# A change to a kernel

A Trainium2 kernel in raw Bass. Each change is traced through the code before it is run; then its result is given, and at the end why.

## The inputs

From the reference program:

~~~python
kernel_name = 'mk_adj_preln_d1_adj_r2_1d6a3f'
_drawn_inputs = setup_inputs
def setup_inputs(seed: int=0):
    np.random.seed(seed)
    _w = jnp.asarray
    def _rec_inputs():
        import jax
        import jax.numpy as jnp
        _gk = jax.random.key(seed)
        x = 0.0002141 + 1 * jax.random.normal(jax.random.fold_in(_gk, 1), (8192, 64), jnp.float32)
        _a = jax.random.bernoulli(jax.random.fold_in(_gk, 2), 0.000976562, (8192, 8192))
        _a = jnp.logical_or(_a, jnp.eye(8192, dtype=bool))
        _af = _a.astype(jnp.float32)
        _af = _af * jax.random.uniform(jax.random.fold_in(_gk, 3), (8192, 8192), jnp.float32, 0.05, 1)
        adj = _af
        return (x, adj)
    x, adj = _rec_inputs()
    def _L0_gnn_setup():
        import jax, jax.numpy as jnp
        import numpy as np
        N = 6144
        D_IN = 64
        D_OUT = 64
        BN_EPS = 1e-05
        LEAKY_SLOPE = 0.01
        def _normalize_adj(A):
            n = A.shape[0]
            idx = jnp.arange(n)
            A = A.at[idx, idx].add(1.0)
            d = jax.lax.rsqrt(A.sum(axis=1))
            return d[:, None] * A * d[None, :]
        key = jax.random.key(seed)
        k_h, k_w, k_b, k_a = jax.random.split(key, 4)
        H = jax.random.normal(k_h, (N, D_IN), dtype=jnp.float32)
        W = jax.random.normal(k_w, (D_IN, D_OUT), dtype=jnp.float32) * (1.0 / np.sqrt(D_IN))
        b = jax.random.normal(k_b, (D_OUT,), dtype=jnp.float32) * 0.01
        gamma = jnp.ones((D_OUT,), dtype=jnp.float32)
        beta = jnp.zeros((D_OUT,), dtype=jnp.float32)
        A = jax.random.uniform(k_a, (N, N), dtype=jnp.float32)
        return {'H': H, 'W': W, 'b': b, 'gamma': gamma, 'beta': beta, 'A': A}
    _L0_gnn_all = _L0_gnn_setup()
    _L0_gnn_in = {k: v for k, v in _L0_gnn_all.items() if k in ('W', 'b', 'gamma', 'beta')}
    del _L0_gnn_all
    return {'x': x, 'adj': adj, 'L0_gnn_W': _L0_gnn_in['W'], 'L0_gnn_b': _L0_gnn_in['b'], 'L0_gnn_gamma': _L0_gnn_in['gamma'], 'L0_gnn_beta': _L0_gnn_in['beta']}
def setup_inputs(seed=0):
    import zlib
    import numpy as np
    out = dict(_drawn_inputs(seed))
    spreads = {'L0_gnn_gamma': (1.0, 0.2), 'L0_gnn_beta': (0.0, 0.1)}
    factors = {'L0_gnn_b': 22.399}
    for name, (base, spread) in spreads.items():
        noise = np.random.default_rng([zlib.crc32(name.encode()), seed]).standard_normal(out[name].shape)
        drawn = base * np.exp(spread * noise) if base else spread * noise
        out[name] = jnp.asarray(drawn.astype(out[name].dtype))
    for name, factor in factors.items():
        out[name] = (out[name] * factor).astype(out[name].dtype)
    return out
~~~

## The kernel

This version passes the check below. Lines that stand in the diff are not repeated here, as marked.

~~~python
from contextlib import ExitStack
import concourse.bass as bass
from concourse import mybir
P = 128
N = 8192
F = 64
# ... lines 7 to 108 stand in the diff
    out_t = out.rearrange("(n p) f -> p n f", p=P)
    NB = N // P
    with ExitStack() as ctx:
        def sb(name, shape, dt=fp32):
            return ctx.enter_context(nc.sbuf_tensor(name, shape, dt))
        def sem(name):
# ... lines 115 to 121 stand in the diff
        lo = sb("lo", [P, RB, TS], fp32r)
        ysplit = sb("ysplit", [P, 2, RB, 2 * F], fp32r)
        closed = sb("closed", [P, TS])
        cst = sb("cst", [P, 2 * P + F])
        ident, half, fold = cst[:, 0:P], cst[:, P:2 * P], cst[:, 2 * P:2 * P + F]
        w2 = sb("w2", [P, 2 * F])
        bias = sb("bias", [P, F])
        gam, bet = sb("gam", [P, 1]), sb("bet", [P, 1])
        junk = sb("junk", [P, RB, TS], bf16)
        rowsum = sb("rowsum", [P, 2, RB, G])
        deg = sb("deg", [P, G, RB])
# ... lines 133 to 155 stand in the diff
        sums_v, sums_a = sem("sums_v"), sem("sums_a")
        diag_ready = sem("diag_ready")
        tp_ready, hi_ready, lo_ready = sem("tp_ready"), sem("hi_ready"), sem("lo_ready")
        used = sem("used")
        y_hi, y_lo = sem("y_hi"), sem("y_lo")
        chain_done = sem("chain_done")
        evacuated, folded, combined = sem("evacuated"), sem("folded"), sem("combined")
        scaled, z_tp, z_stat, z_copied = sem("scaled"), sem("z_tp"), sem("z_stat"), sem("z_copied")
        deg_ready, dinv_ready, y_ready = sem("deg_ready"), sem("dinv_ready"), sem("y_ready")
        v_step, p_step = sem("v_step"), sem("p_step")
        power_set = sem("power_set")
        xc_ready, sq_ready, var_ready, rstd_ready = sem("xc_ready"), sem("sq_ready"), sem("var_ready"), sem("rstd_ready")
        h_ready, ht_tp, ht_ready, x_mm, x_ready = sem("h_ready"), sem("ht_tp"), sem("ht_ready"), sem("x_mm"), sem("x_ready")
        xl_in = sem("xl_in")
        mv_ready, mean_mm, q_ready, var_mm, bnv_ready, bnr_ready, ab_ready = (
# ... lines 171 to 177 stand in the diff
        block = ctx.enter_context(nc.Block())
        @block.sync
        def _(sp):
# ... lines 181 to 197 stand in the diff
                sp.dma_start(out_t[:, CB * t:CB * (t + 1), :],
                             tail_o[:, CB * F * t:CB * F * (t + 1)]).then_inc(out_st, 16)
            sp.wait_ge(out_st, 16 * CH)
        @block.gpsimd
        def _(pool):
            nc.gpsimd.memset(power[:], -0.5).then_inc(power_set, 1)
            pool.wait_ge(power_set, 1)
            seen_groups = [0]
            def scale_group(g):
                pool.wait_ge(deg_ready, g + 1)
                nc.gpsimd.tensor_tensor(dinv[:, g], deg[:, g], power[:, 0:RB], ALU.pow).then_inc(dinv_ready, 1)
                pool.wait_ge(dinv_ready, g + 1)
                pool.wait_ge(x_ready, g // 2 + 1)
                rows = y[:, RB * g:RB * (g + 1), :]
                nc.gpsimd.tensor_tensor(rows, rows, dinv[:, g].unsqueeze(2).to_broadcast([P, RB, F]),
                                        ALU.mult).then_inc(y_ready, 1)
                pool.wait_ge(y_ready, g + 1)
            for n, step in enumerate(steps):
                u = step["use"]
                if u is not None:
                    m, c = u["m"], u["c"]
                    if c == u["g"]:
                        scale_group(c)
                    if m >= 2:
                        pool.wait_ge(used, RB * (m - 1))
                    rows = y[:, RB * c:RB * (c + 1), :]
                    s = ysplit[:, m % 2]
                    nc.gpsimd.tensor_copy(s[:, :, 0:F], rows).then_inc(y_hi, 1)
                    pool.wait_ge(y_hi, m + 1)
                    nc.gpsimd.tensor_tensor(s[:, :, F:2 * F], rows, s[:, :, 0:F].bitcast(fp32),
                                            ALU.subtract).then_inc(y_lo, 1)
                t = prologue(n, 1)
                if t is not None:
                    pool.wait_ge(var_ready, t + 1)
                    nc.gpsimd.tensor_tensor(rstd[:], var[:], power[:], ALU.pow).then_inc(rstd_ready, 1)
            pool.wait_ge(bnv_ready, 1)
            nc.gpsimd.tensor_tensor(fin[:, 3:4], fin[:, 2:3], power[:, 0:1], ALU.pow).then_inc(bnr_ready, 1)
        @block.tensor
        def _(pe):
# ... lines 237 to 243 stand in the diff
                if m >= 1:
# ... lines 245 to 265 stand in the diff
                        pe.wait_ge(combined, k)
                    else:
                        pe.wait_ge(ht_ready, CH)
                    for r in range(RB):
# ... lines 270 to 281 stand in the diff
                    last.then_inc(z_tp, 1)
            pe.wait_ge(const_in, 16)
            u_done = 0
            for n, step in enumerate(steps):
                t = prologue(n, 2)
                if t is not None:
                    pe.wait_ge(h_ready, t + 1)
                    for r in range(RB):
                        last = nc.tensor.transpose(m0[:, P * r:P * (r + 1)],
                                                   xc[:, 2 * r:2 * r + 2, :].rearrange("p b f -> p (b f)"), ident)
                    last.then_inc(ht_tp, 1)
                t = prologue(n, 3)
                if t is not None:
                    if t == 0:
                        pe.wait_ge(w_in, 32)
                    pe.wait_ge(ht_ready, t + 1)
                    if t >= 1:
                        pe.wait_ge(x_ready, t)
                    for r in range(RB):
                        last = nc.tensor.matmul(m1[:, P * r:P * (r + 1)], h_t[:, P * r:P * (r + 1)], w2[:],
                                                start=True, stop=True)
                    last.then_inc(x_mm, 1)
                u = step["use"]
                if u is None:
                    continue
                for j in range(RB):
                    transposes(u, j)
# ... lines 309 to 321 stand in the diff
            pe.wait_ge(q_ready, 1)
            nc.tensor.matmul(m0[:, 0:1], half, fin[:, 1:2], start=True, stop=True).then_inc(var_mm, 1)
            for t in range(CH):
                pe.wait_ge(act_done, t + 1)
                if t >= RB:
                    pe.wait_ge(out_ready, t - RB + 1)
                for r in range(RB):
                    at = CB * F * t + P * r
                    last = nc.tensor.transpose(tp[t % RB][:, P * r:P * (r + 1)], z[:, at:at + P], ident)
                last.then_inc(out_tp, 1)
        @block.scalar
        def _(act):
            act.dma_start(cst[:], consts).then_inc(const_in, 16)
            act.wait_ge(w_zero, 1)
            act.dma_start(w2[0:F, 0:F], w).then_inc(w_in, 16)
            act.dma_start(w2[F:P, F:P], w).then_inc(w_in, 16)
            act.dma_start(bias[:], b.unsqueeze(0).to_broadcast([P, F])).then_inc(small_in, 16)
# ... lines 339 to 358 stand in the diff
                    m = u["m"]
                    for j in range(RB):
                        act.wait_ge(tp_ready, RB * m + j + 1)
# ... lines 362 to 376 stand in the diff
                if t is not None:
                    act.wait_ge(xc_ready, t + 1)
                    nc.scalar.activation(sq, xc, ACT.Square).then_inc(sq_ready, 1)
                t = prologue(n, 2)
                if t is not None:
                    act.wait_ge(ht_tp, t + 1)
                    if t >= 1:
# ... lines 384 to 394 stand in the diff
                nc.scalar.activation(part, part, ACT.Identity, bias=fin[:, 6:7],
                                     scale=fin[:, 5:6]).then_inc(affine, 1)
        @block.vector
        def _(dve):
            nc.vector.memset(w2[:], 0.0).then_inc(w_zero, 1)
            own = [0]
            def link(ins):
# ... lines 402 to 430 stand in the diff
                u = step["use"]
                if u is not None:
                    m = u["m"]
                    for j in range(RB):
                        dve.wait_ge(hi_ready, RB * m + j + 1)
                        if m >= 1:
                            dve.wait_ge(used, RB * (m - 1) + j + 1)
# ... lines 438 to 446 stand in the diff
                    for r in range(RB):
                        at = diag[:, r, P * r:P * (r + 1)]
                        last = nc.vector.tensor_tensor(at, at, ident, ALU.add)
# ... lines 450 to 457 stand in the diff
                    xs = z[:, CB * F * t:CB * F * (t + 1)].rearrange("p (b f) -> p b f", f=F)
                    if t == 0:
                        dve.wait_ge(x_in, 16)
                        dve.wait_ge(const_in, 16)
                        dve.wait_ge(small_in, 80)
                    else:
                        dve.wait_ge(ht_tp, t)
                    link(nc.vector.tensor_reduce(mean[:].unsqueeze(2), xs, AX.X, ALU.add))
                    link(nc.vector.tensor_scalar(mean[:], mean[:], 1.0 / F, None, ALU.mult))
                    nc.vector.tensor_tensor(xc, xs, mean[:].unsqueeze(2).to_broadcast([P, CB, F]),
                                            ALU.subtract).then_inc(xc_ready, 1)
                t = prologue(n, 1)
                if t is not None:
                    dve.wait_ge(sq_ready, t + 1)
                    link(nc.vector.tensor_reduce(var[:].unsqueeze(2), sq, AX.X, ALU.add))
                    nc.vector.tensor_scalar(var[:], var[:], 1.0 / F, LN_EPS, ALU.mult, ALU.add).then_inc(var_ready, 1)
                t = prologue(n, 2)
                if t is not None:
                    dve.wait_ge(rstd_ready, t + 1)
                    link(nc.vector.tensor_scalar(xc, xc, 0.0, None, ALU.max))
                    nc.vector.tensor_tensor(xc, xc, rstd[:].unsqueeze(2).to_broadcast([P, CB, F]),
                                            ALU.mult).then_inc(h_ready, 1)
                t = prologue(n, 3)
                if t is not None:
                    dve.wait_ge(x_mm, t + 1)
                    nc.vector.tensor_tensor(y[:, CB * t:CB * (t + 1), :],
# ... lines 484 to 494 stand in the diff
            dve.wait_ge(mv_ready, 1)
            link(nc.vector.tensor_copy(fin[:, 4:5], m1[:, 0:1]))
            link(nc.vector.tensor_tensor(fin[:, 0:1], mv[:, 0:1], fin[:, 4:5], ALU.subtract))
            link(nc.vector.tensor_tensor(fin[:, 1:2], fin[:, 0:1], fin[:, 0:1], ALU.mult))
            nc.vector.tensor_tensor(fin[:, 1:2], fin[:, 1:2], mv[:, 1:2], ALU.add).then_inc(q_ready, 1)
            dve.wait_ge(var_mm, 1)
            nc.vector.tensor_scalar(fin[:, 2:3], m0[:, 0:1], BN_EPS, None, ALU.add).then_inc(bnv_ready, 1)
            dve.wait_ge(bnr_ready, 1)
            link(nc.vector.tensor_tensor(fin[:, 5:6], fin[:, 3:4], gam[:], ALU.mult))
            link(nc.vector.tensor_tensor(fin[:, 7:8], fin[:, 4:5], fin[:, 5:6], ALU.mult))
            nc.vector.tensor_tensor(fin[:, 6:7], bet[:], fin[:, 7:8], ALU.subtract).then_inc(ab_ready, 1)
            def leaky(t):
                dve.wait_ge(affine, t + 1)
                part = z[:, CB * F * t:CB * F * (t + 1)]
                nc.vector.scalar_tensor_tensor(part, part, SLOPE, part, ALU.mult, ALU.max).then_inc(act_done, 1)
            leaky(0)
            dve.wait_ge(xl_in, 16)
            for t in range(CH):
                if t + 1 < CH:
                    leaky(t + 1)
                dve.wait_ge(out_tp, t + 1)
                span = slice(CB * F * t, CB * F * (t + 1))
                nc.vector.tensor_tensor(tail_o[:, span], tp[t % RB][:], tail_x[:, span],
                                        ALU.add).then_inc(out_ready, 1)
def kernel(x, adj, L0_gnn_W, L0_gnn_b, L0_gnn_gamma, L0_gnn_beta):
    import numpy as np
    import concourse.bacc as bacc
    from concourse.bass_utils import run_bass_kernel_spmd
    eye = np.eye(P, dtype=np.float32)
    same = np.tile(np.eye(F, dtype=np.float32), (2, 1))
    consts = np.concatenate([eye, 0.5 * np.tile(same, (1, 2)), same], axis=1)
    arrays = {"x": x, "adj": adj, "w": L0_gnn_W, "b": L0_gnn_b, "gamma": L0_gnn_gamma, "beta": L0_gnn_beta,
              "consts": consts}
    arrays = {f"{k}_dram": np.ascontiguousarray(v) for k, v in arrays.items()}
    nc = bacc.Bacc("TRN2", target_bir_lowering=False, num_devices=1)
    args = [nc.dram_tensor(k, v.shape, mybir.dt.from_np(v.dtype), kind="ExternalInput").ap()
            for k, v in arrays.items()]
    out = nc.dram_tensor("out_dram", (N, F), mybir.dt.float32, kind="ExternalOutput").ap()
    layer_kernel(nc, *args, out)
    return run_bass_kernel_spmd(nc, [arrays], core_ids=[0]).results[0]["out_dram"]
~~~

## The check

Each version is built for the chip and then run in the instruction-level simulator with its race detector on. The run must end, and the outputs must be finite and agree with the reference within bounds. A version can fail by a data race, a semaphore race, a deadlock, NaN or inf, wrong values, a read of memory that it has not written, or a refusal by the build. The simulator fills memory that was never written with NaN and refuses most reads of bytes that still belong to an earlier tile. The race detector takes semaphore waits and drains, with what follows from them, as order. Queue order serves between TensorE's matmuls and transposes, except in the row-tile case below; on another engine it does not order a compute instruction's write after an earlier compute instruction's read, whatever the distance. It also counts as data races, when nothing orders them, two engines on one PSUM bank and 32-partition quadrant, reads included; two matmuls from different row tiles of one tiling mode into one bank and quadrant; and two Pool instructions in which different Q7 cores both read or both write the same 16 partitions, the cores being counted from each operand's start partition. A wait on an engine's compute instruction covers its earlier compute instructions. Most reads of SBUF or PSUM bytes last written under another tensor's name are refused, padding included.

## Change 1, to the kernel above

~~~diff
--- before.py
+++ after.py
@@ -7,102 +7,135 @@
 TS = 512
 G = N // TS
 RB = TS // P
-RING = 4
+RING = 5
 LAG = 3
-KEEP_FROM = (10, 13)
+BAND = 3
+N_KEEP = (BAND + 1) * BAND
+EARLY = {8: (0, 1), 9: (2, 3)}
+EARLY_TO = 8
+LAST_ROWS = (0, 12, 1, 13, 2, 14, 3, 4, 5, 6, 7, 8, 9, 10, 11)
 CH = 8
 CB = N // P // CH
 LN_EPS = 1e-5
 BN_EPS = 1e-5
 SLOPE = 0.01
 def make_schedule():
+    steps, uses, loads, chains = [], [], [], []
+    count = dict(ring=0, v=0, a=0)
+    arrived = {}
     kept = {}
+    busy = dict(v=0.0, a=0.0)
+    def load(g, c, again=False):
+        if c == g:
+            place = ("diag", 0)
+        elif not again and 0 < c - g <= BAND:
+            place = ("keep", (g % (BAND + 1)) * BAND + c - g - 1)
+        else:
+            place = ("ring", count["ring"] % RING)
+            count["ring"] += 1
+        arrived[place] = arrived.get(place, 0) + 1
+        loads.append(dict(g=g, c=c, place=place, nth=arrived[place], sum=None, use=None))
+        if place[0] != "ring":
+            kept[(g, c)] = loads[-1]
+        return loads[-1]
+    def new_chain(acc):
+        chains.append(dict(acc=acc, uses=[]))
+        return chains[-1]
+    def add_use(ld, chain):
+        u = dict(g=ld["g"], c=ld["c"], chain=chain, load=ld, m=len(uses))
+        uses.append(u)
+        chain["uses"].append(u)
+        ld["use"] = u
+        busy["v"] += 2.4
+        busy["a"] += 1.9
+        return u
+    def summed(ld):
+        now = 2.9 * len(loads)
+        for e in busy:
+            busy[e] = max(busy[e], now - 10)
+        by = "v" if ld["c"] == ld["g"] or busy["v"] + 2.2 <= busy["a"] + 2.45 else "a"
+        busy[by] += 2.2 if by == "v" else 2.45
+        count[by] += 1
+        ld["sum"] = (by, count[by])
+    row_chain = {}
     for g in range(G):
-        for c in range(g + 1, G):
-            if (g, c) >= KEEP_FROM:
-                kept[(g, c)] = len(kept)
-    steps, uses = [], []
-    def use(g, c, chain, src, load):
-        uses.append(dict(g=g, c=c, chain=chain, src=src, load=load, m=len(uses)))
-        return uses[-1]
-    loads = []
-    ring_at = [0]
-    arrived = {}
-    def load(g, c):
-        if c == g:
-            target = ("diag", 0)
-        elif (g, c) in kept:
-            target = ("keep", kept[(g, c)])
-        else:
-            target = ("ring", ring_at[0] % RING)
-            ring_at[0] += 1
-        arrived[target] = arrived.get(target, 0) + 1
-        loads.append(dict(g=g, c=c, target=target, nth=arrived[target]))
-        return loads[-1]
-    diag_load = {}
-    keep_load = {}
-    sums = {"v": 0, "a": 0}
-    for g in range(G):
-        pairs = min(g, G - 1 - g)
+        row_chain[g] = new_chain(g % 2)
+        lower, upper = list(range(g)), list(range(g + 1 + BAND, G)) + list(range(g + 1, min(g + 1 + BAND, G)))
         order = []
-        for i in range(pairs):
-            order += [(i, "a"), (g + 1 + i, "v")]
-        rest = range(2 * g + 1, G) if g < G / 2 else range(pairs, g)
-        order += [(c, "va"[n % 2]) for n, c in enumerate(rest)]
-        lowers = 0
-        for c, by in order:
+        while lower or upper:
+            if len(lower) * (G - 1 - g) >= len(upper) * g and lower:
+                order.append(lower.pop(0))
+            else:
+                order.append(upper.pop(0))
+        extra = []
+        if g >= 1:
+            extra.append((g - 1, g - 1, False, row_chain[g - 1]))
+        if g >= BAND + 1:
+            chain = new_chain((g - 1) % 2)
+            r = g - 1 - BAND
+            extra += [(r, c, False, chain) for c in range(r + 1, r + 1 + BAND)]
+        for r in EARLY.get(g, ()):
+            chain = new_chain((g - 1) % 2)
+            extra += [(r, c, True, chain) for c in range(r + 1 + BAND, EARLY_TO)]
+        first = min(2, g - 1)
+        gap = max(1, (G - 1 - BAND - first) // (len(extra) + 1))
+        lowers = since = 0
+        def do_extra():
+            r, c, again, chain = extra.pop(0)
+            ld = load(r, c, True) if again else kept[(r, c)]
+            steps.append(dict(kind="use", g=r, c=c, load=ld, use=add_use(ld, chain)))
+        for c in order:
+            started = lowers > first or (lowers == first and c < g)
+            if extra and started and (since % gap == 0 or c == g - 1 and extra[0][0:2] == (g - 1, g - 1)):
+                do_extra()
+            since += started
+            while 0 < c - g <= BAND and any(r == g - 1 - BAND for r, *_ in extra):
+                do_extra()
             ld = load(g, c)
-            sums[by] += 1
-            step = dict(kind="tile", g=g, c=c, load=ld, by=by, nth=sums[by], use=None)
-            ld["sum"] = (by, sums[by])
-            if (g, c) in kept:
-                keep_load[(g, c)] = ld
-            steps.append(step)
+            u = None
             if c < g:
-                if lowers == min(2, g - 1):
-                    dl = diag_load[g - 1]
-                    dl["use"] = use(g - 1, g - 1, g - 1, ("diag", 0), dl)
-                    steps.insert(-1, dict(kind="use", g=g - 1, c=g - 1, load=dl, use=dl["use"]))
-                step["use"] = use(g, c, g, ld["target"], ld)
-                ld["use"] = step["use"]
+                u = add_use(ld, row_chain[g])
                 lowers += 1
+            summed(ld)
+            steps.append(dict(kind="tile", g=g, c=c, load=ld, use=u))
+        while extra:
+            do_extra()
         ld = load(g, g)
-        diag_load[g] = ld
-        sums["v"] += 1
-        ld["sum"] = ("v", sums["v"])
-        steps.append(dict(kind="diag", g=g, c=g, load=ld, by="v", nth=sums["v"], use=None))
-    chain = G
-    for g in (0, 14, 1, 13, 2, 12, 3, 11, 4, 10, 5, 6, 7, 8, 9):
-        for n, c in enumerate(range(g + 1, G)):
-            ld = keep_load[(g, c)] if (g, c) in kept else load(g, c)
-            u = use(g, c, chain, ld["target"], ld)
-            ld["use"] = u
-            steps.append(dict(kind="use", g=g, c=c, load=ld, use=u))
-            if g == 0 and n == 1:
-                dl = diag_load[G - 1]
-                u = use(G - 1, G - 1, G - 1, ("diag", 0), dl)
-                dl["use"] = u
-                steps.append(dict(kind="use", g=G - 1, c=G - 1, load=dl, use=u))
-        chain += 1
-    chains = {}
-    for u in uses:
-        chains.setdefault(u["chain"], []).append(u)
-    closes = sorted(chains.values(), key=lambda us: us[-1]["m"])
-    for k, us in enumerate(closes):
-        for u in us:
-            u["first"] = u is us[0]
-            u["last"] = u is us[-1]
-            u["acc"] = u["chain"] % 2
-            u["ends"] = k
-    return steps, uses, loads, [us[-1] for us in closes], len(kept)
+        summed(ld)
+        steps.append(dict(kind="diag", g=g, c=g, load=ld, use=None, sums_a=count["a"]))
+    acc = 0
+    for n, g in enumerate(LAST_ROWS):
+        chain = new_chain(acc)
+        acc = 1 - acc
+        start = (EARLY_TO if g < EARLY_TO - BAND - 1 else g + 1 + BAND) if g < G - 1 - BAND else g + 1
+        for i, c in enumerate(range(start, G)):
+            if n == 0 and i == 2:
+                ld = kept[(G - 1, G - 1)]
+                steps.append(dict(kind="use", g=G - 1, c=G - 1, load=ld, use=add_use(ld, row_chain[G - 1])))
+            ld = kept[(g, c)] if c - g <= BAND else load(g, c, True)
+            steps.append(dict(kind="use", g=g, c=c, load=ld, use=add_use(ld, chain)))
+    chains.sort(key=lambda ch: ch["uses"][-1]["m"])
+    rows = [ch["uses"][0]["g"] for ch in chains]
+    finals = 0
+    for k, ch in enumerate(chains):
+        ch["k"], ch["g"] = k, rows[k]
+        ch["opens"] = rows[k] not in rows[:k]
+        ch["final"] = finals if rows[k] not in rows[k + 1:] else None
+        finals += ch["final"] is not None
+        begins = ch["uses"][0]["m"]
+        before = [o["k"] for o in chains[:k] if o["acc"] == ch["acc"]]
+        assert all(chains[o]["uses"][-1]["m"] < begins for o in before)
+        ch["after"] = max(before, default=None)
+    assert finals == G and len(uses) == G * G
+    return steps, uses, loads, chains
 def layer_kernel(nc, x, adj, w, b, gamma, beta, consts, out):
     fp32, fp32r, bf16 = mybir.dt.float32, mybir.dt.float32r, mybir.dt.bfloat16
     ACT, ALU, AX = mybir.ActivationFunctionType, mybir.AluOpType, mybir.AxisListType
-    steps, uses, loads, closing, n_keep = make_schedule()
+    steps, uses, loads, chains = make_schedule()
     close_at = {}
-    for k, u in enumerate(closing):
+    for ch in chains:
         for stage in range(1, 4):
-            close_at.setdefault(u["m"] + stage, []).append((stage, k))
+            close_at.setdefault(ch["uses"][-1]["m"] + stage, []).append((stage, ch))
     n_uses = len(uses)
     adj_t = adj.rearrange("(g r p) (c k) -> g c p r k", p=P, r=RB, k=TS)
     x_t = x.rearrange("(n p) f -> p n f", p=P)
@@ -115,7 +148,7 @@
             return ctx.enter_context(nc.semaphore(name))
         ring = sb("ring", [P, RING, RB, TS])
         diag = sb("diag", [P, RB, TS])
-        keep = sb("keep", [P, n_keep, RB, TS])
+        keep = sb("keep", [P, N_KEEP, RB, TS])
         y = sb("y", [P, NB, F])
         z = sb("z", [P, NB * F])
         hi = sb("hi", [P, RB, TS], fp32r)
@@ -133,23 +166,23 @@
         dinv = sb("dinv", [P, G, RB])
         power = sb("power", [P, CB])
         mean, var, rstd = sb("mean", [P, CB]), sb("var", [P, CB]), sb("rstd", [P, CB])
-        xc = keep[:, n_keep - 1, 0].rearrange("p (b f) -> p b f", f=F)
-        sq = keep[:, n_keep - 1, 1].rearrange("p (b f) -> p b f", f=F)
+        xc = keep[:, N_KEEP - 1, 0].rearrange("p (b f) -> p b f", f=F)
+        sq = keep[:, N_KEEP - 1, 1].rearrange("p (b f) -> p b f", f=F)
         stats = sb("stats", [P, G, 6])
         mv = sb("mv", [P, 2])
         fin = sb("fin", [P, 8])
         tail_x = keep[:, 0:2].rearrange("p a r k -> p (a r k)")
         tail_o = keep[:, 2:4].rearrange("p a r k -> p (a r k)")
-        h_t = keep[:, n_keep - 1, 2]
+        h_t = keep[:, N_KEEP - 1, 2]
         tp = [ctx.enter_context(nc.psum_tensor(f"tp{j}", [P, TS], fp32)) for j in range(RB)]
         acc = [ctx.enter_context(nc.psum_tensor(f"acc{j}", [P, TS], fp32)) for j in range(2)]
         m0 = ctx.enter_context(nc.psum_tensor("m0", [P, TS], fp32))
         m1 = ctx.enter_context(nc.psum_tensor("m1", [P, TS], fp32))
-        def tile(target):
-            kind, n = target
+        def tile(place):
+            kind, n = place
             return diag[:] if kind == "diag" else (ring if kind == "ring" else keep)[:, n]
         ring_in = [sem(f"ring_in{s}") for s in range(RING)]
-        keep_in = [sem(f"keep_in{s}") for s in range(n_keep)]
+        keep_in = [sem(f"keep_in{s}") for s in range(N_KEEP)]
         diag_in = sem("diag_in")
         x_in, small_in, const_in, w_in = sem("x_in"), sem("small_in"), sem("const_in"), sem("w_in")
         w_zero = sem("w_zero")
@@ -171,7 +204,7 @@
             sem(n) for n in ("mv_ready", "mean_mm", "q_ready", "var_mm", "bnv_ready", "bnr_ready", "ab_ready"))
         affine, act_done, out_tp, out_ready, out_st = sem("affine"), sem("act_done"), sem("out_tp"), sem("out_ready"), sem("out_st")
         def wait_load(eng, ld):
-            kind, n = ld["target"]
+            kind, n = ld["place"]
             eng.wait_ge(diag_in if kind == "diag" else (ring_in if kind == "ring" else keep_in)[n], 16 * ld["nth"])
         def prologue(n, stage):
             return n // 4 if n < 4 * CH and n % 4 == stage else None
@@ -181,17 +214,17 @@
             sp.dma_start(z[:], x_t).then_inc(x_in, 16)
             last = {}
             for ld in loads:
-                before = last.get(ld["target"])
+                before = last.get(ld["place"])
                 if before is not None:
-                    if "sum" in before and before["target"][0] != "diag":
+                    if before["sum"]:
                         sp.wait_ge(sums_v if before["sum"][0] == "v" else sums_a, before["sum"][1])
-                    if "use" in before:
+                    if before["use"]:
                         sp.wait_ge(tp_ready, RB * (before["use"]["m"] + 1))
-                kind, n = ld["target"]
+                kind, n = ld["place"]
                 s = diag_in if kind == "diag" else (ring_in if kind == "ring" else keep_in)[n]
-                sp.dma_start(tile(ld["target"]), adj_t[ld["g"], ld["c"]]).then_inc(s, 16)
-                last[ld["target"]] = ld
-            sp.wait_ge(tp_ready, RB * (1 + max(u["m"] for u in uses if u["src"][0] == "keep")))
+                sp.dma_start(tile(ld["place"]), adj_t[ld["g"], ld["c"]]).then_inc(s, 16)
+                last[ld["place"]] = ld
+            sp.wait_ge(tp_ready, RB * (1 + max(u["m"] for u in uses if u["load"]["place"][0] == "keep")))
             sp.dma_start(tail_x, x_t).then_inc(xl_in, 16)
             for t in range(CH):
                 sp.wait_ge(out_ready, t + 1)
@@ -237,7 +270,7 @@
             def transposes(u, j):
                 m = u["m"]
                 if j == 0:
-                    if u["src"][0] == "diag":
+                    if u["load"]["place"][0] == "diag":
                         pe.wait_ge(diag_ready, u["g"] + 1)
                     else:
                         wait_load(pe, u["load"])
@@ -245,21 +278,24 @@
                     pe.wait_ge(lo_ready, RB * (m - 1) + j + 1)
                 for r in range(RB):
                     last = nc.tensor.transpose(tp[j][:, P * r:P * (r + 1)],
-                                               tile(u["src"])[:, r, P * j:P * (j + 1)], ident)
+                                               tile(u["load"]["place"])[:, r, P * j:P * (j + 1)], ident)
                 last.then_inc(tp_ready, 1)
             def products(u, j):
-                m = u["m"]
+                m, ch = u["m"], u["chain"]
+                first, last = u is ch["uses"][0], u is ch["uses"][-1]
+                bank = acc[ch["acc"]][:]
                 if j == 0:
                     pe.wait_ge(y_lo, m + 1)
-                    if u["first"] and u["chain"] >= 2:
-                        pe.wait_ge(evacuated, [v["chain"] for v in closing].index(u["chain"] - 2) + 1)
+                    if first and ch["after"] is not None:
+                        pe.wait_ge(evacuated, ch["after"] + 1)
                 pe.wait_ge(hi_ready, RB * m + j + 1)
-                nc.tensor.matmul(acc[u["acc"]][:], ysplit[:, m % 2, j, :], hi[:, j, :],
-                                 start=u["first"] and j == 0, stop=False)
+                nc.tensor.matmul(bank, ysplit[:, m % 2, j, :], hi[:, j, :],
+                                 start=first and j == 0, stop=False)
                 pe.wait_ge(lo_ready, RB * m + j + 1)
-                nc.tensor.matmul(acc[u["acc"]][:], ysplit[:, m % 2, j, :], lo[:, j, :],
-                                 start=False, stop=u["last"] and j == RB - 1).then_inc(used, 1)
-            def close(stage, k):
+                nc.tensor.matmul(bank, ysplit[:, m % 2, j, :], lo[:, j, :],
+                                 start=False, stop=last and j == RB - 1).then_inc(used, 1)
+            def close(stage, ch):
+                k, g, f = ch["k"], ch["g"], ch["final"]
                 if stage == 2:
                     pe.wait_ge(evacuated, k + 1)
                     if k >= 1:
@@ -270,12 +306,10 @@
                         last = nc.tensor.matmul(m0[:, F * r:F * (r + 1)], closed[:, P * r:P * (r + 1)], fold,
                                                 start=True, stop=True)
                     last.then_inc(folded, 1)
-                if stage == 3 and k >= G - 1:
-                    f = k - (G - 1)
+                if stage == 3 and f is not None:
                     pe.wait_ge(scaled, f + 1)
                     if f >= 1:
                         pe.wait_ge(z_copied, f)
-                    g = closing[k]["g"]
                     for r in range(2):
                         last = nc.tensor.transpose(m1[:, P * r:P * (r + 1)],
                                                    z[:, 2 * P * g + P * r:2 * P * g + P * (r + 1)], ident)
@@ -309,13 +343,13 @@
                     v = RB * u["m"] + j - LAG
                     if v >= 0:
                         products(uses[v // RB], v % RB)
-                for stage, k in close_at.get(u["m"], ()):
-                    close(stage, k)
+                for stage, ch in close_at.get(u["m"], ()):
+                    close(stage, ch)
             for v in range(RB * n_uses - LAG, RB * n_uses):
                 products(uses[v // RB], v % RB)
             for m in range(n_uses, n_uses + 3):
-                for stage, k in close_at.get(m, ()):
-                    close(stage, k)
+                for stage, ch in close_at.get(m, ()):
+                    close(stage, ch)
             pe.wait_ge(mv_ready, 1)
             pe.wait_ge(z_copied, G)
             nc.tensor.matmul(m1[:, 0:1], half, mv[:, 0:1], start=True, stop=True).then_inc(mean_mm, 1)
@@ -339,20 +373,17 @@
             for s, v in ((gam, gamma), (bet, beta)):
                 for half_at in (0, F):
                     act.dma_start(s[half_at:half_at + F, :], v.unsqueeze(1)).then_inc(small_in, 16)
-            def close(stage, k):
+            def close(stage, ch):
+                k, g, f = ch["k"], ch["g"], ch["final"]
                 if stage == 1:
-                    act.wait_ge(chain_done_value(k)[0], chain_done_value(k)[1])
+                    act.wait_ge(used, RB * (ch["uses"][-1]["m"] + 1))
                     if k >= 1:
                         act.wait_ge(folded, k)
-                    nc.scalar.activation(closed[:], acc[closing[k]["acc"]][:], ACT.Copy).then_inc(evacuated, 1)
-                if stage == 3 and k >= G - 1:
-                    f = k - (G - 1)
-                    g = closing[k]["g"]
+                    nc.scalar.activation(closed[:], acc[ch["acc"]][:], ACT.Copy).then_inc(evacuated, 1)
+                if stage == 3 and f is not None:
                     act.wait_ge(z_stat, f + 1)
                     nc.scalar.activation(z[:, 2 * P * g:2 * P * (g + 1)], m1[:, 0:2 * P],
                                          ACT.Copy).then_inc(z_copied, 1)
-            def chain_done_value(k):
-                return used, RB * (closing[k]["m"] + 1)
             for n, step in enumerate(steps):
                 u = step["use"]
                 if u is not None:
@@ -362,15 +393,16 @@
                         if m >= 1:
                             act.wait_ge(used, RB * (m - 1) + j + 1)
                         nc.scalar.activation(hi[:, j, :], tp[j][:], ACT.Copy).then_inc(hi_ready, 1)
-                if step["kind"] == "tile" and step["by"] == "a":
+                if step["kind"] == "tile" and step["load"]["sum"][0] == "a":
                     wait_load(act, step["load"])
                     g, c = step["g"], step["c"]
                     if g >= 2:
                         act.wait_ge(deg_ready, g - 1)
-                    if step["nth"] > 1:
-                        act.wait_ge(sums_a, step["nth"] - 1)
+                    nth = step["load"]["sum"][1]
+                    if nth > 1:
+                        act.wait_ge(sums_a, nth - 1)
                     for r in range(RB):
-                        last = nc.scalar.activation(junk[:, r, :], tile(step["load"]["target"])[:, r, :], ACT.Copy,
+                        last = nc.scalar.activation(junk[:, r, :], tile(step["load"]["place"])[:, r, :], ACT.Copy,
                                                     accum_out=rowsum[:, g % 2, r, c:c + 1])
                     last.then_inc(sums_a, 1)
                 t = prologue(n, 0)
@@ -384,11 +416,11 @@
                         act.wait_ge(x_mm, t)
                     nc.scalar.activation(h_t, m0[:], ACT.Copy).then_inc(ht_ready, 1)
                 if u is not None:
-                    for stage, k in close_at.get(u["m"], ()):
-                        close(stage, k)
+                    for stage, ch in close_at.get(u["m"], ()):
+                        close(stage, ch)
             for m in range(n_uses, n_uses + 3):
-                for stage, k in close_at.get(m, ()):
-                    close(stage, k)
+                for stage, ch in close_at.get(m, ()):
+                    close(stage, ch)
             act.wait_ge(ab_ready, 1)
             for t in range(CH):
                 part = z[:, CB * F * t:CB * F * (t + 1)]
@@ -402,29 +434,24 @@
                 own[0] += 1
                 ins.then_inc(v_step, 1)
                 dve.wait_ge(v_step, own[0])
-            def close(stage, k):
-                g = closing[k]["g"]
+            def close(stage, ch):
+                k, g, f = ch["k"], ch["g"], ch["final"]
                 zg = z[:, 2 * P * g:2 * P * (g + 1)]
                 if stage == 2:
                     dve.wait_ge(folded, k + 1)
-                    if k < G - 1:
-                        nc.vector.tensor_copy(zg, m0[:, 0:2 * P]).then_inc(combined, 1)
+                    rows = zg.rearrange("p (r f) -> p r f", f=F)
+                    new = m0[:, 0:2 * P].rearrange("p (r f) -> p r f", f=F)
+                    if ch["opens"]:
+                        ins = nc.vector.tensor_copy(zg, m0[:, 0:2 * P])
                     else:
-                        f = k - (G - 1)
-                        rows = zg.rearrange("p (r f) -> p r f", f=F)
-                        new = m0[:, 0:2 * P].rearrange("p (r f) -> p r f", f=F)
-                        by = dinv[:, g].unsqueeze(2).to_broadcast([P, RB, F])
-                        if k > G - 1:
-                            nc.vector.tensor_tensor(rows, new, rows, ALU.add).then_inc(combined, 1)
-                            dve.wait_ge(combined, k + 1)
-                            nc.vector.tensor_tensor(rows, rows, by, ALU.mult).then_inc(scaled, 1)
-                        else:
-                            dve.wait_ge(dinv_ready, G)
-                            link(nc.vector.tensor_tensor(rows, new, by, ALU.mult))
-                            dve.sem_inc(combined, 1)
-                            dve.sem_inc(scaled, 1)
-                if stage == 3 and k >= G - 1:
-                    f = k - (G - 1)
+                        ins = nc.vector.tensor_tensor(rows, new, rows, ALU.add)
+                    ins.then_inc(combined, 1)
+                    if f is not None:
+                        dve.wait_ge(combined, k + 1)
+                        dve.wait_ge(dinv_ready, g + 1)
+                        nc.vector.tensor_tensor(rows, rows, dinv[:, g].unsqueeze(2).to_broadcast([P, RB, F]),
+                                                ALU.mult).then_inc(scaled, 1)
+                if stage == 3 and f is not None:
                     dve.wait_ge(z_tp, f + 1)
                     nc.vector.bn_stats(stats[:, f, :], m1[:, 0:2 * P]).then_inc(z_stat, 1)
             for n, step in enumerate(steps):
@@ -438,9 +465,9 @@
                         nc.vector.tensor_tensor(lo[:, j, :], tp[j][:], hi[:, j, :].bitcast(fp32),
                                                 ALU.subtract).then_inc(lo_ready, 1)
                 g, c = step["g"], step["c"]
-                if step["kind"] == "tile" and step["by"] == "v":
+                if step["kind"] == "tile" and step["load"]["sum"][0] == "v":
                     wait_load(dve, step["load"])
-                    nc.vector.tensor_reduce(rowsum[:, g % 2, :, c:c + 1], tile(step["load"]["target"]),
+                    nc.vector.tensor_reduce(rowsum[:, g % 2, :, c:c + 1], tile(step["load"]["place"]),
                                             AX.X, ALU.add).then_inc(sums_v, 1)
                 if step["kind"] == "diag":
                     wait_load(dve, step["load"])
@@ -450,8 +477,8 @@
                     last.then_inc(diag_ready, 1)
                     dve.wait_ge(diag_ready, g + 1)
                     nc.vector.tensor_reduce(rowsum[:, g % 2, :, c:c + 1], diag[:], AX.X, ALU.add).then_inc(sums_v, 1)
-                    dve.wait_ge(sums_v, step["nth"])
-                    dve.wait_ge(sums_a, max(s["nth"] for s in steps[:n] if s["kind"] == "tile" and s["by"] == "a"))
+                    dve.wait_ge(sums_v, step["load"]["sum"][1])
+                    dve.wait_ge(sums_a, step["sums_a"])
                     nc.vector.tensor_reduce(deg[:, g].unsqueeze(2), rowsum[:, g % 2], AX.X, ALU.add).then_inc(deg_ready, 1)
                 t = prologue(n, 0)
                 if t is not None:
@@ -484,11 +511,11 @@
                                             m1[:].rearrange("p (b f) -> p b f", f=F),
                                             bias[:].unsqueeze(1).to_broadcast([P, CB, F]), ALU.add).then_inc(x_ready, 1)
                 if u is not None:
-                    for stage, k in close_at.get(u["m"], ()):
-                        close(stage, k)
+                    for stage, ch in close_at.get(u["m"], ()):
+                        close(stage, ch)
             for m in range(n_uses, n_uses + 3):
-                for stage, k in close_at.get(m, ()):
-                    close(stage, k)
+                for stage, ch in close_at.get(m, ()):
+                    close(stage, ch)
             dve.wait_ge(z_stat, G)
             nc.vector.bn_aggr(mv[:], stats[:].rearrange("p g s -> p (g s)")).then_inc(mv_ready, 1)
             dve.wait_ge(mean_mm, 1)
~~~

### Trace

1. Hunks in order.
   - Constants and `make_schedule`: RING 4→5, a 12-slot rolling `keep`, early uses, new chains and accumulator banks, `busy` choosing the summing engine.
   - `layer_kernel` head: `close_at` holds chains.
   - Buffers: `keep` size; the `xc`, `sq`, `h_t` aliases move to slot 11.
   - SP: waits on `sum` and `use` of the previous occupant.
   - PE: operands by `place`, `evacuated` wait by `ch["after"]`, `close` by `final`.
   - ACT: same renames, `sums_a` order.
   - DVE: stage 2 now copies or adds, then scales; `sums_a` at the diagonal.

2. Space and semaphores. One tile is 4·512·4 = 8192 B per partition. The old `kept` count is 3+4+3+2+1 = 13, plus ring 4, making 17 tiles. The new one is 12+5 = 17. Space is unchanged, and the load semaphores also stay at 17.

3. Do the asserts hold? Diagonals give 16 uses and lowers 120. Band uses for rows 0–11 give 36. Early uses give 4+3+2+1 = 10. Last phase: rows 0–3 start at 8, giving 32; rows 4–11 start at g+4, giving 8+…+1 = 36; rows 12–14 give 3+2+1 = 6. The uppers are 120, so the total is 256. Each row's last chain is final, 16 in all. Closed.

4. Is `y` group c scaled before any use of it? Pool scales only at `if c == u["g"]`. In row g, `extra[0]` is (g-1,g-1), forced before c = g-1, and band and early columns are at most g-1. In the last phase (15,15) is third, before any c = 15. Row 1: m=0 is (0,0) at n=16, and `x_ready` 1 comes at n=3. Closed.

5. Early deadlock at the first close? PE stage 2 waits `ht_ready` CH, reached at n=30. Row 0 takes n=0..15, row 1 n=16..32, with only m=0 and m=1 in it. Chain 0 ends at m=0, so stage 2 falls at m=2, which is n=33. The prologue is already issued on every queue. Closed.

6. Slot 11 has no previous occupant in `last`, so is DMA (3,6) ordered after the prologue? Slot 11 means g%4=3, c=g+3; first is (3,6), last in row 3's order. Before it, SP has recycled the ring slot of (2,0), waiting `tp_ready` for m=2. That transpose is on PE at n=33, after the last `x_mm` matmul at n=31. `x_mm` waits `ht_ready`, which waits `ht_tp`, which waits `h_ready`, which waits on `rstd_ready` and so on the `sq` reads. All users of `xc`, `sq` and `h_t` precede it.

7. Rolling slots: (g,c) shares its slot with (g+4,c+4). `while 0 < c - g <= BAND and any(...)` puts old row g-4 uses before the new near load, and SP waits `RB * (before["use"]["m"] + 1)`. Row 4: `U5` forces (0,2),(0,3) before load (4,5). The wait names an earlier step, so neither overwriting nor a cycle arises. The sum is also waited, so ACT and DVE reads are covered. Semaphore values 16·nth cannot be overtaken, as each refill waits for its consumers.

8. Could consecutive chain ends deadlock? PE blocks in step m on `pe.wait_ge(evacuated, ch["after"] + 1)` for product (m,0), issued with transposes(m,3). ACT stage 1 of chain k runs at last+1 and waits `folded` k, issued by PE at the end of step last(k-1)+2. The cycle needs k-1 ending at A-1, k ending at A, and a chain after k starting at A+1.
   Row 9 order: L0 U13 L1 U14 L2 L3 U15 L4 U10 L5 L6 U11 L7 U12 L8, with extras before L2 onward. Band row 5 ends before L4; (2,6) follows, then (2,7), L5, (3,7). If (2,6) is x, the band ended at x-2, chain row 2 ends at x+1, and row 3's single use is x+3. It waits for row 2's evacuation, whose ACT step x+2 needs the band's fold, issued at x. Row 3's chain is followed by L6, L7, L8 before `row_chain[10]`, so no cycle.

9. Row 8: extras stand at L2 U14 L3 U15 L4 U9 L5 U10 L6 U11 L7, exactly eleven. Row 1's early chain ends just before L7. `row_chain[9]` reuses that bank two uses later, and row 0's early chain ended at (0,7), four uses before (1,7). Closed.

10. Last phase: row 14 is one use at A (bank 1), row 2 ends at A-1 (bank 0), row 3 starts at A+1 in bank 0 with `after` = row 2. Row 2 is evacuated by ACT at step A, before row 14's close; no cycle. Row 11 at m=255 waits for row 9, which ended at 252. At A+2 PE, ACT and DVE all take stage 3 of row 2 before row 14's later stages, in the same `close_at` order.

11. Banks. In row g, `row_chain[g-1]`, band and early chains use (g-1)%2 one after another, and `row_chain[g]` uses g%2. The loop assert proves no two same-bank chains overlap, so no start flag clears an open group (the Trainium skill's PSUM page says a first matmul clears the whole bank's bits in its quadrants). ACT's read of `acc` waits `used`; the next chain waits `evacuated`.

12. DVE stage 2: `tensor_tensor(rows, new, rows)` reads `z` from an earlier chain. `folded` k+1 follows PE's `pe.wait_ge(combined, k)`, so that write has completed. The scale waits `combined` k+1 and `dinv_ready` g+1. Row 15 both opens and ends: copy, then multiply. Only one input is in PSUM, legal on VectorE by the Trainium skill's PSUM page. The first `z` overwrite at m=2 comes after the prologue reads, which `xc_ready`→`sq_ready` orders.

13. `rowsum` reuse: ACT waits `deg_ready` g-1. DVE's own write after reading parity g-2 needs an order: (g-2,g-2) precedes (g-1,g-2) in row g-1, and DVE's `used` wait there follows `y_lo`, which follows `deg_ready`. Row 2: m=1 waits `used` 1..4 from m=0. Columns switching from ACT to DVE are covered by `dve.wait_ge(sums_a, step["sums_a"])`, which counts all ACT sums so far. `summed` runs in step order, so numbering equals issue order on both engines.

14. Tail: SP waits `tp_ready` of the last keep use before loading slots 0–1. Sums of rows 12–15 were waited at earlier ring refills. `tail_o`, slots 2–3, is written after all `lo` steps.

15. Weighing: no fault was met. The riskiest new access is the DMA of (3,6) over the `xc`/`h_t` alias, closed by `sp.wait_ge(tp_ready, RB * (before["use"]["m"] + 1))` for (2,0). Second is the consecutive closing of row 2, row 14 and row 3, closed by the alternating banks. The forecast is a pass.

Verdict before the run: it passes the check (chance of passing: 87 in 100).

### Result

The version passed the check.

## Why change 1 passed

A near version deadlocked:

~~~text
DeadlockException: Deadlock detected!
simulate(): machine quiescent with 18 timeline(s) still parked — deadlock:
  core 0 I-14274: parked on SemWait { wait: SyncWait { sync_type: semaphore, id: 126, ant_name: Some("tp_ready"), wait_mode: sem_ge_imm, wait_value: Some(449), wait_reg: None }, receive_overhead_ns: 4 }
  core 0 I-1430: parked on SemWait { wait: SyncWait { sync_type: semaphore, id: 129, ant_name: Some("used"), wait_mode: sem_ge_imm, wait_value: Some(448), wait_reg: None }, receive_overhead_ns: 35 }
[cut]
~~~

From that version to this one:

~~~diff
--- before.py
+++ after.py
@@ -79,5 +79,5 @@
             extra += [(r, c, True, chain) for c in range(r + 1 + BAND, EARLY_TO)]
         first = min(2, g - 1)
-        gap = max(1, (G - 1 - first) // (len(extra) + 1))
+        gap = max(1, (G - 1 - BAND - first) // (len(extra) + 1))
         lowers = since = 0
         def do_extra():
@@ -90,4 +90,6 @@
                 do_extra()
             since += started
+            while 0 < c - g <= BAND and any(r == g - 1 - BAND for r, *_ in extra):
+                do_extra()
             ld = load(g, c)
             u = None
~~~

The easiest place to break was the rolling `keep` buffer in row 12. Its order begins L0, U13, L1, and (12,13) takes slot 0, whose previous occupant is (8,9). Before that DMA, SP waits `RB * (before["use"]["m"] + 1)`. The line `while 0 < c - g <= BAND and any(r == g - 1 - BAND for r, *_ in extra):` issues (11,11), (8,9), (8,10) and (8,11) before the load is listed, so SP waits only for uses that need no later load.

In the near version, extras start only at L2. Rows 1 to 11 hold 111 uses, so (12,0) is m=111 and (12,1) is m=112. (12,1) is queued on SP behind (12,13), which waits for the use of (8,9), later than 112 in PE order. PE cannot start 112 without (12,1), so the cycle closes.

The message fits: 449 = 4·112+1 is ACT's `tp_ready` wait for m=112, and 448 = 4·112 is likely Pool's `used` wait for m=113. The cut message does not show SP's and PE's own waits. The deciding rule comes from the code: a queue issues in order, so a load's wait must not need a use whose own load stands behind it on SP.

The trace in hindsight. Step 7 decided the case: it named the forced band uses and SP's wait, and its row 4 trip, "`U5` forces (0,2),(0,3) before load (4,5)", recounts correctly. It tested only row 4. Row 12 is tighter, because the near load U13 comes second in its order, before extras start at L2; the general statement still holds there. The orders and counts in steps 3, 5, 8, 9 and 10 also recount correctly. The simulator pass settles the deadlock doubts of steps 5, 7, 8 and 10 for the simulator; no chip run is shown.

To carry over. When a schedule reuses buffer slots on a rolling basis, check in the row where the refill comes earliest that the old occupant's use precedes, in consumer order, every use whose load is queued behind that refill.
